# A change to a kernel

A Trainium2 kernel in raw Bass. Each change is traced through the code before it is run; then its result is given, and at the end why.

## The inputs

From the reference program:

~~~python
kernel_name = 'mk_xattn_ffn_d2_seqx_r8_ca89b7'
~~~

The reference program's inputs, by name, type and shape:

~~~text
x: float32 [64, 128, 128]
fside_BxSxS_0: float32 [64, 128, 128]
ctx_1024: float32 [64, 120, 128]
L0_xattn_Wq: float32 [128, 128]
L0_xattn_bq: float32 [128]
L0_xattn_Wk: float32 [128, 128]
L0_xattn_bk: float32 [128]
L0_xattn_Wv: float32 [128, 128]
L0_xattn_bv: float32 [128]
L0_xattn_Wp: float32 [128, 128]
L0_xattn_bp: float32 [128]
L0_ffn_wqkv: float32 [24, 128]
L0_ffn_w1: float32 [8, 704, 128]
L0_ffn_w2: float32 [8, 128, 352]
L1_xattn_W_q: float32 [128, 128]
L1_xattn_b_q: float32 [128]
L1_xattn_W_k: float32 [128, 128]
L1_xattn_b_k: float32 [128]
L1_xattn_W_v: float32 [128, 128]
L1_xattn_b_v: float32 [128]
L1_xattn_W_o: float32 [128, 128]
L1_xattn_b_o: float32 [128]
L1_ffn_Wg: float32 [8, 128]
L1_ffn_bg: float32 [8]
L1_ffn_W1: float32 [8, 64, 128]
L1_ffn_W2: float32 [8, 128, 64]
~~~

## The kernel

This version passes the check below. Parts that the changes do not touch are left out, as marked.

~~~python
import concourse.bass as bass
from concourse import mybir
from contextlib import ExitStack, contextmanager
import numpy as np
F32 = mybir.dt.float32
BF16 = mybir.dt.bfloat16
I32 = mybir.dt.int32
ACT = mybir.ActivationFunctionType
ALU = mybir.AluOpType
AX = mybir.AxisListType
B, S, D = 64, 128, 128
H, DH = 16, 8
SC = 120
E = 8
GB = 4
NG = B // GB
EPS = 1e-5
# ... lines 18 to 21 left out
ROW_STEP = 5
# ... lines 23 to 28 stand in the diff
V_PAIR = 3 * (DH + 1)
# ... lines 30 to 38 left out
    def sem(name):
        held.append(nc.alloc_semaphore(tag + name))
        return held[-1]
# ... lines 42 to 44 left out
class Group:
    def __init__(self, pair, par):
        self.pair, self.par = pair, par
    def __add__(self, k):
        t = self.par + k
        return Group(self.pair + t // 2 if t // 2 else self.pair, t % 2)
    @property
    def n(self):
        return self.pair * 2 + self.par
    @property
    def exists(self):
        return not isinstance(self.pair, int) or 0 <= self.n < NG
def wait(eng, sem, value):
    if isinstance(value, int) and value <= 0:
        return
    eng.wait_ge(sem, value)
# ... lines 61 to 68 left out
def attention_layer(nc, x_in, x_out, side_t_in, ctx_in, ctx_t_in, layer, consts, route, stacks, ys=None, expert_w=None,
                    head=None):
    first = layer == 0
# ... lines 72 to 80 left out
    ident, ident_bf, wq, wk, wv, wo, bq, bk, bv_bc, bo_bc, half_neg = consts
    q_scr = nc.dram_tensor(tag + "q_rows", (2, 2, NPART, NPART, DH, H, 2, S), BF16, kind="Internal").ap()
    k_scr = nc.dram_tensor(tag + "k_rows", (2, 2, NPART, DH, H, 2, NK), BF16, kind="Internal").ap()
    NX = 6 if first else 7
    if first:
        jobs = [
            (0, 2, "MT", 2), (1, 0, "KP", 0), (1, 2, "OB", 1), (2, 0, "XT", 0), (2, 1, "AT", 0), (2, 2, "QP", 0),
            (3, 0, "OP", 0), (4, 1, "VP", 0), (5, 0, "MT", 0), (5, 1, "OB", 0),
            (4, 0, "RC", 0), (6, 1, "RX", 0), (7, 0, "RQ", 0),]
# ... lines 90 to 96 stand in the diff
            ("job", 0), ("scores", 0), ("max", 0), ("scores", 1), ("job", 1), ("max", 1), ("values", 0),
            ("values", 1), ("scores", 2), ("max", 2), ("scores", 3), ("job", 2), ("max", 3),]
# ... lines 99 to 102 left out
    def job_group(u, place, name, b):
# ... lines 104 to 109 left out
        if name == "VP":
# ... lines 111 to 122 stand in the diff
    total = 0
# ... lines 124 to 126 left out
    def job_no(g, k):
        if isinstance(g.pair, int):
            return peeled[g.n] + sum(job_runs(g, j) for j in jobs[:k])
# ... lines 130 to 135 stand in the diff
        pb = lambda name, shape, dt=F32: c.enter_context(nc.psum_tensor(tag + name, shape, dt))
        sem = c.enter_context(phase_semaphores(nc, tag))
        two = lambda f: [f(0), f(1)]
        x_t = [sb(f"x{i}", [S, GB, D]) for i in range(NX)]
        ctx_t = two(lambda p: sb(f"ctx{p}", [SC, GB, D])) if first else None
        ctx_T = two(lambda p: sb(f"ctx_T{p}", [D, GB, SC])) if first else None
        stats = sb("stats", [S, GB, 6])
        mv = sb("mv", [S, GB, 2])
        rstd = sb("rstd", [S, GB])
        xn = sb("xn", [S, GB, D])
        xnT = sb("xnT", [D, GB * S])
# ... lines 147 to 169 left out
        x_loaded = two(lambda p: sem(f"x_loaded{p}"))
# ... lines 171 to 174 left out
        stored = two(lambda p: sem(f"stored{p}"))
# ... lines 176 to 181 left out
        aggregated, rstd_ready, normed = sem("aggregated"), sem("rstd_ready"), sem("normed")
        stats_ready, eps_added = sem("stats_ready"), sem("eps_added")
        misc_filled, misc_emptied = sem("misc_filled"), two(lambda p: sem(f"misc_emptied{p}"))
# ... lines 185 to 203 left out
        def emptied(eng, gj, name, b=0):
            n = job_done(gj, name, b) - 1
            if n >= 0:
# ... lines 207 to 214 stand in the diff
            def load_x(gl):
# ... lines 216 to 219 left out
                sp.dma_start(x_t[gl.n % NX][:], x_in[gl.n]).then_inc(x_loaded[q], 16)
# ... lines 221 to 244 left out
            def step(g):
                p, g1, g2, g3, g4, gm = g.par, g + 1, g + 2, g + 3, g + 4, g + -1
                if first and g.n == 1:
# ... lines 248 to 255 stand in the diff
                    if g.exists:
                        wait_apart(sp, sc_filled, sc_no(g, 4 * pr + 4, 0), passed)
                def scratch_free(gs, pr):
                    if gs.exists:
                        wait(sp, st_loaded[gs.par][pr], (gs.pair + 1) * 16 * 2 * NPART)
# ... lines 261 to 337 left out
        def _(pool):
# ... lines 339 to 409 left out
                    def deviation():
                        wait(pool, aggregated, g3.n + 1)
                        nc.gpsimd.tensor_scalar(rstd[:], mv[:, :, 1], EPS, None, ALU.add).then_inc(eps_added, 1)
                        wait(pool, eps_added, g3.n + 1)
                        nc.gpsimd.tensor_tensor(rstd[:], rstd[:], half_neg[:], ALU.pow).then_inc(rstd_ready, 1)
# ... lines 415 to 438 left out
            run_steps(pool, step, LAST_STEP)
# ... lines 440 to 446 stand in the diff
                _, _, name, b = job
                gj = g + job_group(*job)
                act.wait_ge(misc_filled, job_no(g, k) + 1)
                misc, bank_emptied = misc_banks[job_no(g, k) % 2], misc_emptied[job_no(g, k) % 2]
                n0 = KEYS[0]
                by_batch = lambda n: misc[:, 0:GB * n].rearrange("r (b s) -> r b s", b=GB)
# ... lines 453 to 458 left out
                elif name == "KP":
                    wait(act, k_split, gj.n)
                    wait(act, k_written, gj.n * 32)
                    for dst in (kf[:], k_parts[:, 0, :, 0:n0]):
                        ins = nc.scalar.activation(dst, by_batch(n0), ACT.Identity, bias=bk, scale=1.0)
                elif name == "MT":
                    pr = b // 2
                    if (gj + -1).exists:
                        act.wait_ge(shift_loaded[(gj + -1).par][pr], ((gj + -1).pair + 1) * 32)
                    ins = nc.scalar.copy(mT[pr][:], misc[0:4 * H, 0:S // 2].bitcast(BF16))
                elif name == "XT":
                    ins = nc.scalar.copy(xnT[:], misc[:])
                elif name == "AT":
# ... lines 472 to 477 stand in the diff
                for r in range(2):
                    act.dma_start(q_st[gj.par][SHIFT_ROW + r:SHIFT_ROW + r + 1, pr],
                                  mT[pr][r * 2 * H:(r + 1) * 2 * H, :]).then_inc(shift_loaded[gj.par][pr], 16)
            def cast_context(g2):
                act.wait_ge(ctx_T_loaded[g2.par], (g2.pair + 1) * 16)
                wait(act, k_split, g2.n)
# ... lines 484 to 519 left out
        def _(dve):
# ... lines 521 to 538 left out
            def evac(g, k, job):
# ... lines 540 to 555 left out
                elif name == "OB":
# ... lines 557 to 562 left out
                    dve.wait_ge(recip_ready, gj.n * 2 + b + 1)
                    for quarter in range(2):
                        at = (1 - quarter) * (DH + 1)
                        last = nc.vector.tensor_tensor(
                            att[:, 2 * b:2 * b + 2].rearrange("q b (t r a) d -> q a (b t) r d", t=2, a=2)[:, quarter],
                            o_v[:, :, :, at:at + DH], rden[:, quarter].unsqueeze(3).to_broadcast([S, 4, 4, DH]), ALU.mult)
# ... lines 569 to 574 stand in the diff
                    nc.vector.tensor_tensor(out_t[gj.par][:].rearrange("s b d -> s (b d)"), misc[:],
                                            x_t[gj.n % NX][:].rearrange("s b d -> s (b d)"), ALU.add).then_inc(bank_emptied, 1)
            def statistics(g3, part):
                if part == 0:
                    if first:
                        dve.wait_ge(x_loaded[g3.par], (g3.pair + 1) * 16)
                    else:
                        dve.wait_ge(routed_added[1][g3.par], (g3.pair + 1) * 16)
                    wait(dve, aggregated, g3.n)
                if part < 2:
                    for b in range(2 * part, 2 * part + 2):
                        nc.vector.bn_stats(stats[:, b], x_t[g3.n % NX][:, b]).then_inc(stats_ready, 1)
                else:
                    wait_apart(dve, stats_ready, (g3.n + 1) * GB, passed)
                    if first:
                        wait(dve, normed, g3.n)
                    for b in range(GB):
                        last = nc.vector.bn_aggr(mv[:, b], stats[:, b])
                    last.then_inc(aggregated, 1)
            def normalise(g3, part):
                if part == 0:
                    dve.wait_ge(rstd_ready, g3.n + 1)
                    wait(dve, misc_filled, job_done(g3 + -1, "XT"))
                for b in range(2 * part, 2 * part + 2):
                    last = nc.vector.tensor_scalar(xn[:, b], x_t[g3.n % NX][:, b], mv[:, b, 0:1], rstd[:, b:b + 1],
                                                   ALU.subtract, ALU.mult)
                if part == 1:
                    last.then_inc(normed, 1)
# ... lines 603 to 652 left out
            def step(g):
# ... lines 654 to 661 left out
                for u in range(UPS):
                    for what, i in UNIT:
# ... lines 664 to 669 left out
                        elif what == "max":
                            if g1.exists:
                                row_maxima(g1, u // 2, (u % 2) * MT_PER_U + i)
# ... lines 673 to 682 stand in the diff
                if first and g.n == -2:
# ... lines 684 to 688 left out
        def _(pe):
            mm = nc.tensor.matmul
            def fill(g, k, job):
# ... lines 692 to 721 left out
                elif name == "AT":
                    emptied(pe, gj, "OB", 1)
                    for j in range(GB):
                        last = nc.tensor.transpose(misc[:, j * S:(j + 1) * S], att[:, j].rearrange("q h d -> q (h d)"), ident[:])
                elif name == "OP":
# ... lines 727 to 732 stand in the diff
# ... lines 733 to 795 left out
def constants(nc, c, w_attn, b_attn, b_rows, wqkv_t, route):
    sb = lambda name, shape, dt=F32: c.enter_context(nc.sbuf_tensor("C_" + name, shape, dt))
    ident, ident_bf, half_neg = sb("ident", [128, 128]), sb("ident_bf", [128, 128], BF16), sb("half_neg", [S, GB])
    w, bias, bias_bc = sb("w", [D, 8, D]), sb("bias", [D, 4]), sb("bias_bc", [S, 4, D])
    route.ident, route.half_neg = ident, half_neg
    route.before, route.ones, route.wT = sb("before", [128, 128], BF16), sb("ones", [128, 128], BF16), sb("wT", [D, 3 * E])
    with ExitStack() as p:
        sem = p.enter_context(phase_semaphores(nc, "C_"))
        bias_loaded, cleared, made, steps = (sem(n) for n in ("bias_loaded", "cleared", "made", "steps"))
# ... lines 805 to 812 left out
        def _(pool):
# ... lines 814 to 821 left out
            done(nc.gpsimd.affine_select(out=route.before[:], in_=route.ones[:], compare_op=ALU.is_gt, fill=0.0, base=0,
                                         pattern=[[1, 128]], channel_multiplier=-1))
# ... lines 824 to 827 left out
# ... lines 828 to 833 stand in the diff
        @block.vector
        def _(dve):
            dve.wait_ge(made, 1)
# ... lines 837 to 844 left out
TOP = 2
REGION = TOKENS + S
ROW = D + 4
# ... lines 848 to 856 left out
        self.nc, self.route = nc, route
        self.out_t, self.passed, self.emptied = out_t, passed, emptied
        sb = lambda name, shape, dt=F32: c.enter_context(nc.sbuf_tensor("R_" + name, shape, dt))
        two = lambda f: [f(0), f(1)]
        self.stats, self.mv, self.rstd = sb("stats", [S, GB, 6]), sb("mv", [S, GB, 2]), sb("rstd", [S, GB])
        self.xn = [sb(f"xn{i}", [S, TOP, GB, ROW]) for i in range(XN_RING)]
        self.xnT, self.qkv = sb("xnT", [D, GB * S]), sb("qkv", [S, GB, 3 * E])
        self.products = sb("products", [S, GB, E, E])
        self.exps = sb("exps", [S, GB, E, E])
        self.max, self.sum, self.weighted, self.logits = (sb(n, [S, GB, E]) for n in ("max", "sum", "weighted", "logits"))
        self.top, self.top_i = sb("top", [S, GB, 8]), sb("top_i", [S, GB, 8], mybir.dt.uint32)
        self.idx_f, self.gap, self.e2 = sb("idx_f", [S, GB, TOP]), sb("gap", [S, GB]), sb("e2", [S, GB])
        self.den, self.g0 = sb("den", [S, GB]), sb("g0", [S, GB])
        self.picked, self.picked_pos = sb("picked", [S, GB, TOP, E]), sb("picked_pos", [S, GB, TOP, E])
# ... lines 871 to 885 left out
    def statistics(self, dve, g, part):
        if part == 0:
            self.emptied(dve, g, "OP")
            wait(dve, self.aggregated, g.n)
        if part < 2:
            for b in range(2 * part, 2 * part + 2):
                self.nc.vector.bn_stats(self.stats[:, b], self.out_t[g.par][:, b]).then_inc(self.stats_ready, 1)
        else:
            wait_apart(dve, self.stats_ready, (g.n + 1) * GB, self.passed)
            wait(dve, self.normed, g.n)
            for b in range(GB):
                last = self.nc.vector.bn_aggr(self.mv[:, b], self.stats[:, b])
            last.then_inc(self.aggregated, 1)
    def normalise(self, eng, vec, g):
        eng.wait_ge(self.rstd_ready, g.n + 1)
        wait(eng, self.scattered[g.n % XN_RING][0], g.n // XN_RING * GB * 16)
        rows = self.xn[g.n % XN_RING]
        for b in range(GB):
            last = vec.tensor_scalar(rows[:, 0, b, 0:D], self.out_t[g.par][:, b], self.mv[:, b, 0:1],
                                     self.rstd[:, b:b + 1], ALU.subtract, ALU.mult)
        last.then_inc(self.normed, 1)
# ... lines 907 to 946 left out
    def pick(self, dve, g, part):
        v, picks = self.nc.vector, [S, GB, TOP, E]
        if part == 0:
            self.after(dve, g, "top")
            v.tensor_tensor(self.gap[:], self.top[:, :, 1], self.top[:, :, 0], ALU.subtract).then_inc(self.gap_ready, 1)
            for b in range(GB):
                last = v.max_index(self.top_i[:, b], self.top[:, b], self.logits[:, b])
            self.made(last)
        elif part == 1:
            self.after(dve, g, "top_index")
            self.made(v.tensor_copy(self.idx_f[:], self.top_i[:, :, 0:TOP]))
            self.after(dve, g, "index")
            self.made(v.tensor_tensor(self.picked[:], self.route.iota_e[:].unsqueeze(1).unsqueeze(1).to_broadcast(picks),
                                      self.idx_f[:].unsqueeze(3).to_broadcast(picks), ALU.is_equal))
        else:
            self.after(dve, g, "picked")
            v.tensor_tensor(self.hits[:], self.picked[:, :, 0], self.picked[:, :, 1], ALU.add).then_inc(self.hits_ready, 1)
    def form_slots(self, dve, g, part):
        v, picks = self.nc.vector, [S, GB, TOP, E]
# ... lines 966 to 989 left out
        links = [0]
        def link(ins):
            links[0] += 1
            ins.then_inc(r.table_order, 1)
            dve.wait_ge(r.table_order, links[0])
# ... lines 995 to 1025 left out
        mm = self.nc.tensor.matmul
# ... lines 1027 to 1046 left out
    def deviation(self, pool, g):
        wait(pool, self.normed, g.n)
        wait_apart(pool, self.aggregated, g.n + 1, self.passed)
        self.nc.gpsimd.tensor_scalar(self.rstd[:], self.mv[:, :, 1], EPS, None, ALU.add).then_inc(self.eps_added, 1)
        wait_apart(pool, self.eps_added, g.n + 1, self.passed)
        self.nc.gpsimd.tensor_tensor(self.rstd[:], self.rstd[:], self.route.half_neg[:], ALU.pow).then_inc(self.rstd_ready, 1)
# ... lines 1053 to 1073 left out
        two = lambda name, columns: [c.enter_context(nc.sbuf_tensor(f"{name}{p}", [128, columns], BF16)) for p in range(2)]
# ... lines 1075 to 1083 left out
class Route:
    def __init__(self, nc, c, xs):
        sb = lambda name, shape, dt=F32: c.enter_context(nc.sbuf_tensor("route_" + name, shape, dt))
        sem = c.enter_context(phase_semaphores(nc, "route_"))
        self.consts_loaded, self.w1_loaded, self.w2_loaded = sem("consts_loaded"), sem("w1_loaded"), sem("w2_loaded")
        self.zeroed, self.ends_ready, self.table_order = sem("zeroed"), sem("ends_ready"), sem("table_order")
# ... lines 1090 to 1095 stand in the diff
        self.iota_t, self.iota_ti = sb("iota_t", [S, TILE_COLUMNS]), sb("iota_ti", [S, TILE_COLUMNS], I32)
# ... lines 1097 to 1100 left out
def expert_tiles(nc, ys, route, stacks):
    xs, tile_row, tile_expert = route.xs, route.tile_row, route.tile_expert
    with ExitStack() as c:
        sb = lambda name, shape, dt=F32: c.enter_context(nc.sbuf_tensor("M_" + name, shape, dt))
        pb = lambda name, shape, dt=F32: c.enter_context(nc.psum_tensor("M_" + name, shape, dt))
        sem = c.enter_context(phase_semaphores(nc, "M_"))
        two = lambda f: [f(0), f(1)]
        ident = route.ident
        W1, W2 = 2 * FP, FC * D
        w1_all, w2_all = stacks.w1(), stacks.w2()
        NX, NY, NW, PIECES = 6, 4, 3, 16
        w1 = [sb(f"w1_{i}", [D, W1]) for i in range(NW)]
        w2 = [sb(f"w2_{i}", [128, W2]) for i in range(NW)]
        x_t = [sb(f"x{i}", [S, ROW]) for i in range(NX)]
# ... lines 1115 to 1120 left out
        x_loaded = [sem(f"x_loaded{i}") for i in range(NX)]
        x_turned, xT_ready, a_done, g_done, silu_ready, hT_ready, y_done, y_ready, w1_ready, w2_ready = (sem(n) for n in
            ("x_turned", "xT_ready", "a_done", "g_done", "silu_ready", "hT_ready", "y_done", "y_ready", "w1_ready", "w2_ready"))
        y_stored = [sem(f"y_stored{i}") for i in range(NY)]
        block = c.enter_context(nc.Block())
        def has(t):
            return 0 <= t < TILES
# ... lines 1128 to 1208 left out
        def _(dve):
# ... lines 1210 to 1215 left out
            def step(t):
# ... lines 1217 to 1230 left out
                if has(ty):
                    p = ty % 2
                    dve.wait_ge(y_done, ty + 1)
                    wait(dve, y_stored[ty % NY], ty // NY * 16)
                    nc.vector.tensor_scalar(y_t[ty % NY][:], ps_y[p][:, 0:D], x_t[ty % NX][:, D:D + 1], None,
                                            ALU.mult).then_inc(y_ready, 1)
            run(step)
# ... lines 1238 to 1243 stand in the diff
        sem = c.enter_context(phase_semaphores(nc, "F0_"))
# ... lines 1245 to 1417 stand in the diff
            def add_up(g, b):
                if b == 0:
                    pe.wait_ge(gated, (g + 1) * CH)
                    wait(pe, summed, g - 1)
                for j in range(CH):
                    last = nc.tensor.matmul(ps_y[g % 2][:, b * D:(b + 1) * D], hg[g % 2][:, j, b * S:(b + 1) * S], w2T[:, j],
                                            start=(j == 0), stop=(j == CH - 1))
# ... lines 1425 to 1443 stand in the diff
                        add_up(g - 1, 2 + j)
            run(step)
        @block.scalar
        def _(act):
            def gelu(g, j):
                n = g * CH + j
                act.wait_ge(hidden, n + 1)
                wait(act, gated, n - NH + 1)
# ... lines 1452 to 1477 stand in the diff
            run(step)
# ... lines 1479 to 1490 stand in the diff
                    dve.wait_ge(spread_loaded[g % NGB], (g // NGB + 1) * 32)
# ... lines 1492 to 1529 stand in the diff
                        gate(g, 2 + j)
                gy = g - 1
                if has(gy):
                    dve.wait_ge(y_done, gy + 1)
# ... lines 1534 to 1538 left out
def encoder(nc, a, out):
    x1, x3 = (nc.dram_tensor(n, (NG, S, GB, D), F32, kind="Internal").ap() for n in ("x1", "x3"))
# ... lines 1541 to 1543 left out
        route, stacks = Route(nc, c, xs), Stacks(nc, c)
# ... lines 1545 to 1548 left out
        head = AdapterHead(nc, c, route, x3, a["wg_t"], a["bg"], a["W1_t"], a["W2_t"])
# ... lines 1550 to 1590 left out
~~~

## The check

Each version is built for the chip and then run in the instruction-level simulator with its race detector on. The run must end, and the outputs must be finite and agree with the reference within bounds. A version can fail by a data race, a semaphore race, a deadlock, NaN or inf, wrong values, a read of memory that it has not written, or a refusal by the build. The simulator fills memory that was never written with NaN and refuses most reads of bytes that still belong to an earlier tile.

## Change 1, to the kernel above

~~~diff
--- before.py
+++ after.py
@@ -23,6 +23,8 @@
 BLOCK_ROWS = NPART * DH
 TERM_TOP = ROW_STEP * (BLOCK_ROWS - 1) + NPART
 SHIFT_ROW = 120
+HEAD_GROUPS = 2
+HEAD_JOBS = ("FX", "FL", "FG")
 STACK_ROWS = SHIFT_ROW + 2
 HALF = H // 2
 PAIRS = H // 2
@@ -90,7 +92,8 @@
     else:
         jobs = [
             (0, 0, "QP", 0), (0, 0, "VP", 0), (0, 1, "MT", 2), (1, 0, "KP", 0), (2, 0, "OB", 1), (3, 0, "AT", 0), (4, 0, "OP", 0),
-            (5, 1, "MT", 0), (6, 0, "OB", 0), (7, 0, "XT", 0),]
+            (5, 1, "MT", 0), (6, 0, "OB", 0), (7, 0, "XT", 0),
+            (2, 1, "FX", 0), (3, 1, "FL", 0), (4, 0, "FX", 1), (5, 0, "FL", 1), (6, 1, "FG", 0), (0, 0, "FG", 1)]
     jobs.sort()
     if first:
         UNIT = [
@@ -111,12 +114,18 @@
             return 1 if first else 0
         if name == "RC":
             return -2
+        if name in HEAD_JOBS:
+            return 0
         if name in ("AT", "OP", "RX", "RQ"):
             return -1
         if name == "OB":
             return -1 if u < 3 else 0
         return 1 if u >= 2 else 0
+    def head_step(name, b):
+        return Group(0, 0) + (NG if (name, b) == ("FG", 1) else NG - 1)
     def job_runs(g, job):
+        if job[2] in HEAD_JOBS:
+            return g.n == head_step(*job[2:]).n
         return (g + job_group(*job)).exists
     NJ = len(jobs)
     peeled = {}
@@ -130,6 +139,8 @@
         return g.n * NJ + (peeled[LOOP0] - LOOP0 * NJ + k)
     def job_done(gj, name, b=0):
         k = [j[2:] for j in jobs].index((name, b))
+        if name in HEAD_JOBS:
+            return job_no(head_step(name, b), k) + 1
         return job_no(gj + -job_group(*jobs[k]), k) + 1 if gj.exists else 0
     with ExitStack() as c:
         sb = lambda name, shape, dt=F32: c.enter_context(nc.sbuf_tensor(tag + name, shape, dt))
@@ -207,8 +218,8 @@
                 eng.wait_ge(misc_emptied[n % 2], n // 2 + 1)
         if first:
             rt = Router(nc, c, route, sem, out_t, passed, emptied)
-        ON_ACT = ("QP", "KP", "MT", "RX", "RQ", "RC") + (("XT", "AT") if first else ())
-        ON_DVE = ("VP", "OB", "OP") + (() if first else ("XT", "AT"))
+        ON_ACT = ("QP", "KP", "MT", "RX", "RQ", "RC", "FX", "FG") + (("XT", "AT") if first else ())
+        ON_DVE = ("VP", "OB", "OP") + (() if first else ("XT", "AT", "FL"))
         block = c.enter_context(nc.Block())
         @block.sync
         def _(sp):
@@ -248,8 +259,12 @@
                     zero_spare_rows()
                 if first and g.n == NG:
                     load_expert_weights()
-                if not first and g.n == NG - 1:
+                if not first and g.n == NG - 2:
                     head.load(sp, stored)
+                if not first and g.n == NG:
+                    for k in range(HEAD_GROUPS):
+                        emptied(sp, gm, "FG", k)
+                        head.send_gates(sp, k)
                 if first and g3.exists:
                     load_ctx(g3)
                 def free(pr):
@@ -440,7 +455,11 @@
             if first:
                 rt.scattering_done(pool)
             else:
-                head.deviation(pool)
+                head.deviation(pool, 0)
+                head.deviation(pool, 1)
+                head.form_gates(pool, 0)
+                head.deviation(pool, 2)
+                head.form_gates(pool, 1)
         @block.scalar
         def _(act):
             def evac(g, k, job):
@@ -472,6 +491,10 @@
                     ins = nc.scalar.copy(attT[:], misc[:])
                 elif name in ("RX", "RQ", "RC"):
                     ins = rt.take(act, gj, name, misc)
+                elif name == "FX":
+                    ins = nc.scalar.copy(head.xnT[b][:], by_batch(S))
+                elif name == "FG":
+                    ins = nc.scalar.copy(head.gateT[b][:], misc[0:E * GB, 0:S])
                 ins.then_inc(bank_emptied, 1)
             def send_shifts(gj, pr):
                 emptied(act, gj, "MT", 2 * pr)
@@ -569,6 +592,10 @@
                     last.then_inc(bank_emptied, 1)
                 elif name == "AT":
                     nc.vector.tensor_copy(attT[:], misc[:]).then_inc(bank_emptied, 1)
+                elif name == "FL":
+                    head.add_bias(dve, b, misc[:, 0:GB * E].rearrange("s (b e) -> s b e", b=GB)).then_inc(bank_emptied, 1)
+                    emptied(dve, gj, "FL", b)
+                    head.pick(dve)
                 elif name == "OP":
                     dve.wait_ge(res_ready, gj.n + 1)
                     wait(dve, stored[gj.par], gj.pair * 16)
@@ -673,10 +700,18 @@
                             between(g, u, i)
                     if u % 4 == 3 and g1.exists:
                         shift_parts(g1, u // 4)
-                    if not first and (g.n, u) == (NG, 2):
-                        head.statistics(dve)
-                    if not first and (g.n, u) == (NG, 4):
-                        head.normalise(dve)
+                    if not first and (g.n, u) == (NG - 1, 0):
+                        head.statistics(dve, 0)
+                    if not first and (g.n, u) == (NG - 1, 1):
+                        head.normalise(dve, 0)
+                        head.statistics(dve, 1)
+                    if not first and (g.n, u) == (NG - 1, 3):
+                        dve.wait_ge(misc_filled, job_done(g, "FX", 0))
+                        head.normalise(dve, 1)
+                        head.statistics(dve, 2)
+                    if not first and (g.n, u) == (NG - 1, 7):
+                        dve.wait_ge(misc_filled, job_done(g, "FX", 1))
+                        head.normalise(dve, 2)
                     if first and (g.n, u) == (NG, 4):
                         rt.normalise(dve, nc.vector, g + -1)
                         rt.copy_rows(dve, nc.vector, g + -1)
@@ -727,6 +762,18 @@
                     emptied(pe, gj, "AT")
                     for j in range(GB):
                         last = mm(misc[:, j * D:(j + 1) * D], attT[:, j * S:(j + 1) * S], wo[:], start=True, stop=True)
+                elif name == "FX":
+                    pe.wait_ge(head.normed, b + 1)
+                    for j in range(GB):
+                        last = nc.tensor.transpose(misc[:, j * S:(j + 1) * S], head.xn[:, j], ident[:])
+                elif name == "FL":
+                    pe.wait_ge(head.loaded, 16 * 4)
+                    emptied(pe, gj, "FX", b)
+                    for j in range(GB):
+                        last = mm(misc[:, j * E:(j + 1) * E], head.xnT[b][:, j], head.wgT[:], start=True, stop=True)
+                elif name == "FG":
+                    pe.wait_ge(head.gates_ready, b + 1)
+                    last = nc.tensor.transpose(misc[0:E * GB, 0:S], head.gate_e[b][:].rearrange("s e b -> s (e b)"), ident[:])
                 last.then_inc(misc_filled, 1)
             def scores(g, u, i):
                 b, hf, p = u // 2, u % 2, g.par
@@ -828,6 +875,8 @@
             done(nc.gpsimd.iota(route.iota_ti[:], pattern=[[S, TILE_COLUMNS]], base=0, channel_multiplier=1))
             done(nc.gpsimd.tensor_copy(route.iota_t[:], route.iota_ti[:]))
             done(nc.gpsimd.iota(route.row_i[:], pattern=[[S * GB, TOP], [1, GB]], base=0, channel_multiplier=GB))
+            nc.gpsimd.memset(route.euler[:], float(np.e))
+            nc.gpsimd.memset(route.neg_one[:], -1.0)
             done(nc.gpsimd.memset(route.zeros[:], 0.0))
             done(nc.gpsimd.iota(route.zeros[:, :, D + 1].bitcast(I32), pattern=[[S, E]], base=TOKENS * TOP,
                                 channel_multiplier=1))
@@ -1090,6 +1139,7 @@
         self.xs = xs
         self.count, self.region0 = sb("count", [S, E]), sb("region0", [S, E])
         self.iota_e, self.iota_ei = sb("iota_e", [S, E]), sb("iota_ei", [S, E], I32)
+        self.euler, self.neg_one = sb("euler", [S, GB]), sb("neg_one", [S, GB])
         self.row_i = sb("row_i", [S, TOP, GB], I32)
         self.tile_row, self.tile_expert = sb("tile_row", [S, TILE_COLUMNS], I32), sb("tile_expert", [S, TILE_COLUMNS], I32)
         self.end_row, self.zeros = sb("end_row", [1, E], I32), sb("zeros", [S, E, ROW])
@@ -1238,6 +1288,7 @@
 R = 64
 ER = E * R
 SCALING = 2.0
+X_RING = 4
 class AdapterHead:
     def __init__(self, nc, c, route, x_v, wg_t, bg, W1_t, W2_t):
         sb = lambda name, shape, dt=F32: c.enter_context(nc.sbuf_tensor("F_" + name, shape, dt))
@@ -1245,173 +1296,201 @@
         two = lambda f: [f(0), f(1)]
         self.nc, self.route, self.x_v = nc, route, x_v
         self.weights = wg_t, bg, W1_t, W2_t
+        self.gate_rows = nc.dram_tensor("F_gate_rows", (2, E, GB * S), F32, kind="Internal").ap()
         self.bg_bc = sb("bg_bc", [S, E])
         self.wgT, self.w1T, self.w2T = sb("wgT", [D, E]), sb("w1T", [D, ER]), sb("w2T", [128, ER // 128, D])
-        self.x_t = two(lambda p: sb(f"x{p}", [S, GB, D]))
+        self.x_t = [sb(f"x{i}", [S, GB, D]) for i in range(X_RING)]
         self.stats, self.mv, self.rstd, self.xn = (sb("stats", [S, GB, 6]), sb("mv", [S, GB, 2]), sb("rstd", [S, GB]),
                                                    sb("xn", [S, GB, D]))
-        self.loaded, self.x_loaded = sem("loaded"), two(lambda p: sem(f"x_loaded{p}"))
+        self.xnT = two(lambda p: sb(f"xnT{p}", [D, GB, S]))
+        self.lg, self.top = sb("lg", [S, GB, E]), sb("top", [S, GB, 8])
+        self.top_i, self.idx_f = sb("top_i", [S, GB, 8], mybir.dt.uint32), sb("idx_f", [S, GB, TOP])
+        self.diff, self.e2, self.den = sb("diff", [S, GB]), sb("e2", [S, GB]), sb("den", [S, GB])
+        self.gates, self.oh = sb("gates", [S, GB, TOP]), sb("oh", [S, GB, TOP, E])
+        self.gate_e = two(lambda p: sb(f"gate_e{p}", [S, E, GB]))
+        self.gateT = two(lambda p: sb(f"gateT{p}", [E * GB, S]))
+        self.spread = two(lambda p: sb(f"spread{p}", [128, ER // 128, GB * S]))
+        self.loaded, self.x_loaded = sem("loaded"), [sem(f"x_loaded{i}") for i in range(X_RING)]
         self.stats_ready, self.aggregated, self.eps_added, self.rstd_ready, self.normed = (sem(n) for n in (
             "stats_ready", "aggregated", "eps_added", "rstd_ready", "normed"))
+        self.order, self.pool_order, self.picked, self.gates_ready = (sem(n) for n in ("order", "pool_order", "picked", "gates_ready"))
+        self.gate_written = two(lambda p: sem(f"gate_written{p}"))
+        self.spread_loaded = two(lambda p: sem(f"spread_loaded{p}"))
+        self.links, self.pool_links = [0], [0]
     def load(self, sp, stored):
         wg_t, bg, W1_t, W2_t = self.weights
-        for p in range(2):
-            sp.wait_ge(stored[p], 16)
-            sp.dma_start(self.x_t[p][:], self.x_v[p]).then_inc(self.x_loaded[p], 16)
+        for i in range(X_RING):
+            sp.wait_ge(stored[i % 2], (i // 2 + 1) * 16)
+            sp.dma_start(self.x_t[i][:], self.x_v[i]).then_inc(self.x_loaded[i], 16)
         sp.dma_start(self.wgT[:], wg_t).then_inc(self.loaded, 16)
         sp.dma_start(self.bg_bc[:], bg.unsqueeze(0).to_broadcast([S, E])).then_inc(self.loaded, 16)
         sp.dma_start(self.w1T[:], W1_t).then_inc(self.loaded, 16)
         sp.dma_start(self.w2T[:], W2_t).then_inc(self.loaded, 16)
-    def statistics(self, dve):
-        dve.wait_ge(self.x_loaded[0], 16)
+    def statistics(self, dve, g):
+        dve.wait_ge(self.x_loaded[g % X_RING], (g // X_RING + 1) * 16)
+        wait(dve, self.rstd_ready, g)
         for j in range(GB):
-            self.nc.vector.bn_stats(self.stats[:, j], self.x_t[0][:, j]).then_inc(self.stats_ready, 1)
-        dve.wait_ge(self.stats_ready, GB)
+            self.nc.vector.bn_stats(self.stats[:, j], self.x_t[g % X_RING][:, j]).then_inc(self.stats_ready, 1)
+        dve.wait_ge(self.stats_ready, (g + 1) * GB)
         for j in range(GB):
             last = self.nc.vector.bn_aggr(self.mv[:, j], self.stats[:, j])
         last.then_inc(self.aggregated, 1)
-    def deviation(self, pool):
-        pool.wait_ge(self.aggregated, 1)
+    def deviation(self, pool, g):
+        pool.wait_ge(self.aggregated, g + 1)
+        wait(pool, self.normed, g)
         self.nc.gpsimd.tensor_scalar(self.rstd[:], self.mv[:, :, 1], EPS, None, ALU.add).then_inc(self.eps_added, 1)
-        pool.wait_ge(self.eps_added, 1)
+        pool.wait_ge(self.eps_added, g + 1)
         self.nc.gpsimd.tensor_tensor(self.rstd[:], self.rstd[:], self.route.half_neg[:], ALU.pow).then_inc(self.rstd_ready, 1)
-    def normalise(self, dve):
-        dve.wait_ge(self.rstd_ready, 1)
+    def normalise(self, dve, g):
+        dve.wait_ge(self.rstd_ready, g + 1)
         for j in range(GB):
-            last = self.nc.vector.tensor_scalar(self.xn[:, j], self.x_t[0][:, j], self.mv[:, j, 0:1], self.rstd[:, j:j + 1],
+            last = self.nc.vector.tensor_scalar(self.xn[:, j], self.x_t[g][:, j], self.mv[:, j, 0:1], self.rstd[:, j:j + 1],
                                                 ALU.subtract, ALU.mult)
         last.then_inc(self.normed, 1)
+    def link(self, dve, ins):
+        self.links[0] += 1
+        ins.then_inc(self.order, 1)
+        dve.wait_ge(self.order, self.links[0])
+    def pool_link(self, pool, ins):
+        self.pool_links[0] += 1
+        ins.then_inc(self.pool_order, 1)
+        pool.wait_ge(self.pool_order, self.pool_links[0])
+    def add_bias(self, dve, g, logits):
+        wait(dve, self.gates_ready, g)
+        return self.nc.vector.tensor_tensor(self.lg[:], logits, self.bg_bc[:].unsqueeze(1).to_broadcast([S, GB, E]), ALU.add)
+    def pick(self, dve):
+        v_, picks = self.nc.vector, [S, GB, TOP, E]
+        for j in range(GB):
+            last = v_.max(self.top[:, j], self.lg[:, j])
+        self.link(dve, last)
+        v_.tensor_tensor(self.diff[:], self.top[:, :, 1], self.top[:, :, 0], ALU.subtract)
+        for j in range(GB):
+            last = v_.max_index(self.top_i[:, j], self.top[:, j], self.lg[:, j])
+        self.link(dve, last)
+        self.link(dve, v_.tensor_copy(self.idx_f[:], self.top_i[:, :, 0:TOP]))
+        v_.tensor_tensor(self.oh[:], self.route.iota_e[:].unsqueeze(1).unsqueeze(1).to_broadcast(picks),
+                         self.idx_f[:].unsqueeze(3).to_broadcast(picks), ALU.is_equal).then_inc(self.picked, 1)
+    def form_gates(self, pool, g):
+        p_, gates, oh, picks = self.nc.gpsimd, self.gates, self.oh, [S, GB, TOP, E]
+        pool.wait_ge(self.picked, g + 1)
+        self.pool_link(pool, p_.tensor_tensor(self.e2[:], self.route.euler[:], self.diff[:], ALU.pow))
+        self.pool_link(pool, p_.tensor_scalar(self.den[:], self.e2[:], 1.0, None, ALU.add))
+        self.pool_link(pool, p_.tensor_tensor(gates[:, :, 0], self.den[:], self.route.neg_one[:], ALU.pow))
+        self.pool_link(pool, p_.tensor_tensor(gates[:, :, 1], self.e2[:], gates[:, :, 0], ALU.mult))
+        self.pool_link(pool, p_.tensor_tensor(oh[:], oh[:], gates[:].unsqueeze(3).to_broadcast(picks), ALU.mult))
+        p_.tensor_tensor(self.gate_e[g % 2][:].rearrange("s e b -> s b e"), oh[:, :, 0], oh[:, :, 1], ALU.add).then_inc(
+            self.gates_ready, 1)
+    def spread_rows(self, sp, g, spread, spread_loaded):
+        for k in range(2):
+            sp.dma_start(spread[k * R:(k + 1) * R],
+                         self.gate_rows[g % 2].rearrange("(j k) n -> k j n", k=2)[k].unsqueeze(0).to_broadcast(
+                             [R, ER // 128, GB * S])).then_inc(spread_loaded, 16)
+    def send_gates(self, sp, g):
+        sp.dma_start(self.gate_rows[g % 2].rearrange("e (b s) -> (e b) s", b=GB), self.gateT[g % 2][:]).then_inc(
+            self.gate_written[g % 2], 16)
+        sp.wait_ge(self.gate_written[g % 2], (g // 2 + 1) * 16)
+        self.spread_rows(sp, g, self.spread[g], self.spread_loaded[g])
 def adapter_layer(nc, x_v, o_v, head):
     CH = ER // 128
     NXT, NH, NGB = 4, 3, 3
-    gate_rows = nc.dram_tensor("F_gate_rows", (2, E, GB * S), F32, kind="Internal").ap()
     with ExitStack() as c:
         sb = lambda name, shape, dt=F32: c.enter_context(nc.sbuf_tensor("F_" + name, shape, dt))
         pb = lambda name, shape, dt=F32: c.enter_context(nc.psum_tensor("F_" + name, shape, dt))
         sem = c.enter_context(phase_semaphores(nc, "F_"))
         two = lambda f: [f(0), f(1)]
         ident, half_neg = head.route.ident, head.route.half_neg
-        euler, neg_one = sb("euler", [S, GB]), sb("neg_one", [S, GB])
-        iota_e, iota_ei = sb("iota_e", [S, E]), sb("iota_ei", [S, E], I32)
-        bg_bc, wgT, w1T, w2T, x_t = head.bg_bc, head.wgT, head.w1T, head.w2T, head.x_t
+        wgT, w1T, w2T, x_t = head.wgT, head.w1T, head.w2T, head.x_t
         res_t = two(lambda p: sb(f"res{p}", [S, GB, D]))
-        stats, mv, rstd, xn = head.stats, head.mv, head.rstd, head.xn
+        mv, rstd, xn = head.mv, head.rstd, head.xn
         neg_mean, shift = sb("neg_mean", [S, GB]), sb("shift", [S, GB])
-        xnT = [sb(f"xnT{i}", [D, GB, S]) for i in range(NXT)]
-        lg, top = sb("lg", [S, GB, E]), sb("top", [S, GB, 8])
-        top_i, idx_f = sb("top_i", [S, GB, 8], mybir.dt.uint32), sb("idx_f", [S, GB, TOP])
-        diff, e2, den = sb("diff", [S, GB]), sb("e2", [S, GB]), sb("den", [S, GB])
-        gates = sb("gates", [S, GB, TOP])
-        oh = sb("oh", [S, GB, TOP, E])
-        gate_e = two(lambda p: sb(f"gate_e{p}", [S, E, GB]))
-        gateT = two(lambda p: sb(f"gateT{p}", [E * GB, S]))
-        spread = [sb(f"spread{i}", [128, CH, GB * S]) for i in range(NGB)]
+        xnT = head.xnT + [sb(f"xnT{i}", [D, GB, S]) for i in range(2, NXT)]
+        gate_e, gateT = head.gate_e, head.gateT
+        spread = head.spread + [sb("spread2", [128, CH, GB * S])]
         h_t = [sb(f"h{i}", [128, GB * S]) for i in range(NH)]
         hg = two(lambda p: sb(f"hg{p}", [128, CH, GB * S]))
         out_t = two(lambda p: sb(f"out{p}", [S, GB, D]))
         ps_x, ps_l, ps_g = pb("ps_x", [D, GB, S]), pb("ps_l", [S, GB, E]), pb("ps_g", [E * GB, 512])
         ps_h = [pb(f"ps_h{i}", [128, 512]) for i in range(NH)]
         ps_y = two(lambda p: pb(f"ps_y{p}", [S, 512]))
-        loaded, cleared, made, order, pool_order = head.loaded, sem("cleared"), sem("made"), sem("order"), sem("pool_order")
         x_loaded, (res_loaded, stored) = head.x_loaded, (two(lambda p: sem(f"{n}{p}")) for n in ("res_loaded", "stored"))
-        stats_ready, aggregated, eps_added = head.stats_ready, head.aggregated, head.eps_added
-        rstd_ready, normed = head.rstd_ready, head.normed
-        gate_written, spread_loaded = two(lambda p: sem(f"gate_written{p}")), [sem(f"spread_loaded{i}") for i in range(NGB)]
-        (x_turned, xT_ready, logits_done, picked, gates_ready, gate_turned, gateT_ready, hidden, gelu_ready, gated, y_done,
+        aggregated, rstd_ready, normed = head.aggregated, head.rstd_ready, head.normed
+        picked, gates_ready, gate_written = head.picked, head.gates_ready, head.gate_written
+        spread_loaded = head.spread_loaded + [sem("spread_loaded2")]
+        (x_turned, xT_ready, logits_done, bias_added, gate_turned, gateT_ready, hidden, gelu_ready, gated, y_done,
          summed) = (sem(n) for n in (
-            "x_turned", "xT_ready", "logits_done", "picked", "gates_ready", "gate_turned", "gateT_ready", "hidden", "gelu_ready",
+            "x_turned", "xT_ready", "logits_done", "bias_added", "gate_turned", "gateT_ready", "hidden", "gelu_ready",
             "gated", "y_done", "summed"))
         block = c.enter_context(nc.Block())
         def has(g):
             return 0 <= g < NG
+        def fresh(g):
+            return HEAD_GROUPS <= g < NG
+        def past(g):
+            return g - HEAD_GROUPS
         def run(step):
-            for g in range(-4, NG + 2):
+            for g in range(-2, NG + 2):
                 step(g)
         @block.sync
         def _(sp):
             def step(g):
-                gx, gs, gm = g + 5, g + 2, g - 2
-                if has(gx) and gx >= 2:
-                    sp.wait_ge(normed, gx - 1)
-                    sp.dma_start(x_t[gx % 2][:], x_v[gx]).then_inc(x_loaded[gx % 2], 16)
+                gx, gs, gm = g + 6, g + 2, g - 2
+                if has(gx) and gx >= X_RING:
+                    sp.wait_ge(normed, gx - X_RING + 1)
+                    sp.dma_start(x_t[gx % X_RING][:], x_v[gx]).then_inc(x_loaded[gx % X_RING], 16)
                 if has(g):
                     wait(sp, summed, g - 1)
                     sp.dma_start(res_t[g % 2][:], x_v[g]).then_inc(res_loaded[g % 2], 16)
                 if has(gm):
                     sp.wait_ge(summed, gm + 1)
                     sp.dma_start(o_v[gm], out_t[gm % 2][:]).then_inc(stored[gm % 2], 16)
-                if has(gs):
-                    sp.wait_ge(gateT_ready, gs + 1)
-                    if has(gs - 2):
-                        sp.wait_ge(spread_loaded[(gs - 2) % NGB], ((gs - 2) // NGB + 1) * 32)
-                    sp.dma_start(gate_rows[gs % 2].rearrange("e (b s) -> (e b) s", b=GB), gateT[gs % 2][:]).then_inc(
+                if fresh(gs):
+                    sp.wait_ge(gateT_ready, past(gs) + 1)
+                    sp.wait_ge(spread_loaded[(gs - 2) % NGB], ((gs - 2) // NGB + 1) * 32)
+                    sp.dma_start(head.gate_rows[gs % 2].rearrange("e (b s) -> (e b) s", b=GB), gateT[gs % 2][:]).then_inc(
                         gate_written[gs % 2], 16)
                     sp.wait_ge(gate_written[gs % 2], (gs // 2 + 1) * 16)
                     wait(sp, gated, (gs - NGB + 1) * CH)
-                    for k in range(2):
-                        sp.dma_start(spread[gs % NGB][k * R:(k + 1) * R],
-                                     gate_rows[gs % 2].rearrange("(j k) n -> k j n", k=2)[k].unsqueeze(0).to_broadcast(
-                                         [R, CH, GB * S])).then_inc(spread_loaded[gs % NGB], 16)
+                    head.spread_rows(sp, gs, spread[gs % NGB], spread_loaded[gs % NGB])
             run(step)
             for p in range(2):
                 sp.wait_ge(stored[p], NG // 2 * 16)
         @block.gpsimd
         def _(pool):
-            nc.gpsimd.iota(iota_ei[:], pattern=[[1, E]], base=0, channel_multiplier=0).then_inc(cleared, 1)
-            pool.wait_ge(cleared, 1)
-            nc.gpsimd.tensor_copy(iota_e[:], iota_ei[:]).then_inc(made, 1)
-            nc.gpsimd.memset(euler[:], float(np.e)).then_inc(cleared, 1)
-            nc.gpsimd.memset(neg_one[:], -1.0).then_inc(cleared, 1)
-            pool.wait_ge(cleared, 3)
-            pool.wait_ge(made, 1)
-            links = [0]
-            def link(ins):
-                links[0] += 1
-                ins.then_inc(pool_order, 1)
-                pool.wait_ge(pool_order, links[0])
             def step(g):
                 g3, g4 = g + 3, g + 4
-                if has(g4) and g4 > 0:
+                if has(g4) and g4 > HEAD_GROUPS:
                     pool.wait_ge(aggregated, g4 + 1)
-                    wait(pool, normed, g4)
+                    pool.wait_ge(normed, g4)
                     nc.gpsimd.tensor_scalar(neg_mean[:], mv[:, :, 0], -1.0, None, ALU.mult)
-                    link(nc.gpsimd.tensor_scalar(rstd[:], mv[:, :, 1], EPS, None, ALU.add))
-                    link(nc.gpsimd.tensor_tensor(rstd[:], rstd[:], half_neg[:], ALU.pow))
+                    head.pool_link(pool, nc.gpsimd.tensor_scalar(rstd[:], mv[:, :, 1], EPS, None, ALU.add))
+                    head.pool_link(pool, nc.gpsimd.tensor_tensor(rstd[:], rstd[:], half_neg[:], ALU.pow))
                     nc.gpsimd.tensor_tensor(shift[:], neg_mean[:], rstd[:], ALU.mult).then_inc(rstd_ready, 1)
-                if has(g3):
-                    picks = [S, GB, TOP, E]
-                    pool.wait_ge(picked, g3 + 1)
-                    wait(pool, gate_turned, g3 - 1)
-                    link(nc.gpsimd.tensor_tensor(e2[:], euler[:], diff[:], ALU.pow))
-                    link(nc.gpsimd.tensor_scalar(den[:], e2[:], 1.0, None, ALU.add))
-                    link(nc.gpsimd.tensor_tensor(gates[:, :, 0], den[:], neg_one[:], ALU.pow))
-                    link(nc.gpsimd.tensor_tensor(gates[:, :, 1], e2[:], gates[:, :, 0], ALU.mult))
-                    link(nc.gpsimd.tensor_tensor(oh[:], oh[:], gates[:].unsqueeze(3).to_broadcast(picks), ALU.mult))
-                    nc.gpsimd.tensor_tensor(gate_e[g3 % 2][:].rearrange("s e b -> s b e"), oh[:, :, 0], oh[:, :, 1],
-                                            ALU.add).then_inc(gates_ready, 1)
+                if fresh(g3):
+                    wait(pool, gate_turned, past(g3) - 1)
+                    head.form_gates(pool, g3)
             run(step)
         @block.tensor
         def _(pe):
             def turn_x(g):
                 pe.wait_ge(normed, g + 1)
-                wait(pe, xT_ready, g)
+                wait(pe, xT_ready, past(g))
                 for j in range(GB):
                     last = nc.tensor.transpose(ps_x[:, j], xn[:, j], ident[:])
                 last.then_inc(x_turned, 1)
             def logits(g):
-                if g == 0:
-                    pe.wait_ge(loaded, 16 * 4)
-                pe.wait_ge(xT_ready, g + 1)
-                wait(pe, picked, g)
+                pe.wait_ge(xT_ready, past(g) + 1)
+                wait(pe, bias_added, past(g))
                 for j in range(GB):
                     last = nc.tensor.matmul(ps_l[:, j], xnT[g % NXT][:, j], wgT[:], start=True, stop=True)
                 last.then_inc(logits_done, 1)
             def turn_gates(g):
                 pe.wait_ge(gates_ready, g + 1)
-                wait(pe, gateT_ready, g)
+                wait(pe, gateT_ready, past(g))
                 nc.tensor.transpose(ps_g[:, 0:S], gate_e[g % 2][:].rearrange("s e b -> s (e b)"), ident[:]).then_inc(gate_turned, 1)
             def hide(g, j):
                 n = g * CH + j
+                if j == 0:
+                    wait(pe, xT_ready, past(g) + 1)
                 wait(pe, gelu_ready, n - NH + 1)
                 nc.tensor.matmul(ps_h[n % NH][:], w1T[:, j * 128:(j + 1) * 128], xnT[g % NXT][:].rearrange("d b s -> d (b s)"),
                                  start=True, stop=True).then_inc(hidden, 1)
@@ -1425,19 +1504,19 @@
                 if b == GB - 1:
                     last.then_inc(y_done, 1)
             def step(g):
-                if has(g + 3):
+                if fresh(g + 3):
                     turn_x(g + 3)
                 for j in range(2):
                     if has(g):
                         hide(g, j)
-                if has(g + 3):
+                if fresh(g + 3):
                     logits(g + 3)
                 for j in range(2):
                     if has(g - 1):
                         add_up(g - 1, j)
                     if has(g):
                         hide(g, 2 + j)
-                    if j == 0 and has(g + 2):
+                    if j == 0 and fresh(g + 2):
                         turn_gates(g + 2)
                 for j in range(2):
                     if has(g - 1):
@@ -1452,26 +1531,25 @@
                 nc.scalar.activation(h_t[n % NH][:], ps_h[n % NH][:], ACT.Gelu).then_inc(gelu_ready, 1)
             def step(g):
                 g2, g3, g4 = g + 2, g + 3, g + 4
-                if has(g3):
-                    act.wait_ge(x_turned, g3 + 1)
+                if fresh(g3):
+                    act.wait_ge(x_turned, past(g3) + 1)
                     wait(act, hidden, (g3 - NXT + 1) * CH)
                     nc.scalar.copy(xnT[g3 % NXT][:], ps_x[:]).then_inc(xT_ready, 1)
                 for j in range(2):
                     if has(g):
                         gelu(g, j)
-                if has(g4) and g4 > 0:
+                if has(g4) and g4 > HEAD_GROUPS:
                     act.wait_ge(rstd_ready, g4 + 1)
-                    act.wait_ge(x_turned, g4)
+                    act.wait_ge(x_turned, past(g4))
                     for j in range(GB):
-                        last = nc.scalar.activation(xn[:, j], x_t[g4 % 2][:, j], ACT.Identity, bias=shift[:, j:j + 1],
+                        last = nc.scalar.activation(xn[:, j], x_t[g4 % X_RING][:, j], ACT.Identity, bias=shift[:, j:j + 1],
                                                     scale=rstd[:, j:j + 1])
                     last.then_inc(normed, 1)
                 if has(g):
                     gelu(g, 2)
-                if has(g2):
-                    act.wait_ge(gate_turned, g2 + 1)
-                    if has(g2 - 2):
-                        act.wait_ge(gate_written[g2 % 2], g2 // 2 * 16)
+                if fresh(g2):
+                    act.wait_ge(gate_turned, past(g2) + 1)
+                    act.wait_ge(gate_written[g2 % 2], g2 // 2 * 16)
                     nc.scalar.copy(gateT[g2 % 2][:], ps_g[:, 0:S]).then_inc(gateT_ready, 1)
                 if has(g):
                     gelu(g, 3)
@@ -1479,12 +1557,6 @@
         @block.vector
         def _(dve):
             v_ = nc.vector
-            dve.wait_ge(made, 1)
-            links = [0]
-            def link(ins):
-                links[0] += 1
-                ins.then_inc(order, 1)
-                dve.wait_ge(order, links[0])
             def gate(g, j):
                 n = g * CH + j
                 if j == 0:
@@ -1492,38 +1564,19 @@
                     wait(dve, y_done, g - 1)
                 dve.wait_ge(gelu_ready, n + 1)
                 v_.tensor_tensor(hg[g % 2][:, j], h_t[n % NH][:], spread[g % NGB][:, j], ALU.mult).then_inc(gated, 1)
-            def statistics(g):
-                dve.wait_ge(x_loaded[g % 2], (g // 2 + 1) * 16)
-                wait(dve, rstd_ready, g)
-                for j in range(GB):
-                    v_.bn_stats(stats[:, j], x_t[g % 2][:, j]).then_inc(stats_ready, 1)
-                dve.wait_ge(stats_ready, (g + 1) * GB)
-                for j in range(GB):
-                    last = v_.bn_aggr(mv[:, j], stats[:, j])
-                last.then_inc(aggregated, 1)
             def pick(g):
-                dve.wait_ge(logits_done, g + 1)
-                wait(dve, gates_ready, g)
-                link(v_.tensor_tensor(lg[:], ps_l[:], bg_bc[:].unsqueeze(1).to_broadcast([S, GB, E]), ALU.add))
-                for j in range(GB):
-                    last = v_.max(top[:, j], lg[:, j])
-                link(last)
-                v_.tensor_tensor(diff[:], top[:, :, 1], top[:, :, 0], ALU.subtract)
-                for j in range(GB):
-                    last = v_.max_index(top_i[:, j], top[:, j], lg[:, j])
-                link(last)
-                link(v_.tensor_copy(idx_f[:], top_i[:, :, 0:TOP]))
-                picks = [S, GB, TOP, E]
-                v_.tensor_tensor(oh[:], iota_e[:].unsqueeze(1).unsqueeze(1).to_broadcast(picks),
-                                 idx_f[:].unsqueeze(3).to_broadcast(picks), ALU.is_equal).then_inc(picked, 1)
+                dve.wait_ge(logits_done, past(g) + 1)
+                head.add_bias(dve, g, ps_l[:]).then_inc(bias_added, 1)
+                dve.wait_ge(bias_added, past(g) + 1)
+                head.pick(dve)
             def step(g):
                 g3, g4 = g + 3, g + 4
-                if has(g4) and g4 > 0:
-                    statistics(g4)
+                if has(g4) and g4 > HEAD_GROUPS:
+                    head.statistics(dve, g4)
                 for j in range(2):
                     if has(g):
                         gate(g, j)
-                if has(g3):
+                if fresh(g3):
                     pick(g3)
                 for j in range(2):
                     if has(g):
~~~

### Trace

1. Hunks in order.
- Constants `HEAD_GROUPS = 2` and `HEAD_JOBS`.
- Six jobs (FX, FL, FG for b = 0, 1) added to the layer-1 list.
- `job_group`, `head_step`, `job_runs` and `job_done` learn them; `ON_ACT`/`ON_DVE` assign their evacuations.
- SP: `head.load` moves to step NG-2; at step NG it waits for FG and calls `send_gates`.
- Pool tail: three `deviation`, two `form_gates`.
- ACT, DVE and PE branches for FX, FL, FG on the two `misc` banks; DVE statistics/normalise at steps (15, u=0, 1, 3, 7).
- `euler`, `neg_one` move to `Route`.
- `AdapterHead` gains xnT, gate and spread buffers, `gate_rows`, semaphores and methods.
- `adapter_layer` starts at step -2; groups 0 and 1 skip turning, logits and gates; counters use `past(g)`; the x ring grows to 4.

2. Numbering of jobs. NG = 64/4 = 16. `head_step` gives `Group(0, 0) + 15` = pair 7, par 1, n 15; FG 1 gives pair 8, par 0, n 16. `job_no` sums `job_runs(g, j)` over earlier jobs, so at step 15 the five head jobs are counted and at step 16 FG 1. Would `g.n * NJ`, with NJ now 16, break a symbolic step? That branch needs a non-integer pair. Layer 1 indexes Python lists with `x_t[g.n % NX]`, NX = 7, which a pair variable could hardly serve, so the steps appear unrolled. `run_steps` is left out; the printed indexing points to integers.

3. Places. FX at (2,1), (4,0); FL at (3,1), (5,0); FG at (6,1), (0,0). Places 0 and 1 were already in use in this list, and (0,0) already held QP and VP, so several jobs share a place. At step 16 QP and VP do not exist, so FG 1 goes first.

4. The load. `sp.wait_ge(stored[i % 2], (i // 2 + 1) * 16)`: i = 0, 1 want 16; i = 2, 3 want 32. Could group 4's store fill the 32 early? OP writes `out_t` only after `wait(dve, stored[gj.par], gj.pair * 16)`, so group 4's store follows completion of group 2's. The order holds.

5. Chain at step 15. DVE after u=0: statistics(0), x_loaded[0] 16, aggregated 1. Pool: rstd_ready 1. DVE after u=1: normalise(0), normed 1, then statistics(1), whose `wait(dve, rstd_ready, 1)` is met; aggregated 2. PE at (2,1): FX 0 waits normed 1. Pool deviation(1) waits aggregated 2, normed 1. ACT copies xnT[0]. FL 0 waits loaded 64 and FX emptied. DVE adds the bias, waits for its own increment, picks: picked 1. After u=3: misc_filled of FX 0 protects xn, then rstd_ready 2, normalise(1), statistics(2), which needs rstd_ready 2 and gives aggregated 3. Pool form_gates(0): gates_ready 1; deviation(2): aggregated 3, normed 2. FX 1, FL 1 with gates_ready 1 before lg, diff and oh are overwritten. FG 0 takes gates_ready 1; form_gates(1) takes picked 2; normalise(2) at u=7 takes FX 1 filled and rstd_ready 3; FG 1 takes gates_ready 2. No cycle inside the head.

6. Can Pool reach its tail in time? DVE blocks at (15, 1) until Pool has finished every step. If Pool waited in step 15 or 16 for later DVE work, there would be a cycle. Its printed work, `deviation` for g3, has ended by step 12. Attention output is normalised from PSUM, which Pool cannot read. `res_ready` may be Pool's; its lines are left out, and x_t holds a ring of 7, so that work has no visible need of late OP jobs. The deciding lines are not printed; this stays the main risk.

7. mv reuse. normalise(g) reads mv, then bn_aggr for g+1 overwrites it, both on DVE, whose queue is strict FIFO, with the drained pipeline and waits on `rstd_ready` and `stats_ready` between. Pool's read of mv precedes rstd_ready. No reader is left behind.

8. Operands. FX: four fp32 transposes of [128,128] fill 512 columns, one bank; the copy's view is [128,4,128], matching xnT. FL: four [S, 8] outputs, each `start=True, stop=True`; clearing bits leaves earlier columns' data. FG: [S,32] turned to [32,128], and ACT reads `misc[0:E * GB, 0:S]`. Pool works on SBUF only. Shapes are legal.

9. Constants. The memsets of euler and neg_one have no increment. Their first reader is Pool at least two phases later, same partitions and so the same Q7 cores, with `done(...)` work after them. `route.iota_e` already serves layer 0. Nothing is unwritten.

10. SP at step 16. FG k emptied, then gateT to gate_rows[k], gate_written[k] 16, then two spreads, 32 on spread_loaded[k]. FG depends on no step-16 SP transfer that is printed. A DMA that reads gate_rows follows its completion wait.

11. Adapter counters, first trips. Step -2: SP gx = 4, normed 1, slot 0 free. Step -1: turn_x(2) wants normed 3, which the head gave; x_turned 1; xT_ready 1; logits(2); bias_added 1; picked 3; gates_ready 3. statistics(3): x_loaded[3] 16, rstd_ready 3; Pool aggregated 4, normed 3; ACT normalises 3 after x_turned 1, so xn is free. Step 0: turn_gates(2) on gates_ready 3, gateT copy after gate_written[0] 16, SP waits spread_loaded[0] 32 before overwriting gate_rows[0], then gate_written[0] 32. Agreed.

12. Removed order: hide(0) no longer follows logits(0) in this block. For g = 0, 1 xnT comes from the earlier phase; for g = 2, `wait(pe, xT_ready, past(g) + 1)` wants 1. Slot reuse: g3 = 4 waits hidden 4, slot 0. gate_e: g3 = 4 waits gate_turned 1, turn of 2. Spread slot 0 for group 3 waits gated 4. Middle, g = 8: hide wants xT_ready 7 = groups 2 to 8. Last: gx = 15 at step 9, slot 3, normed 12; turn_x(15) at step 12 wants xT_ready 13, groups 2 to 14. Counts close.

13. Link counters. `links` and `pool_links` persist with their semaphores, which are allocated by the head under `F0_`; Pool stands at 10 after two gate formations and step -1 begins with 11 and 12. Names F_xnT2/3 and F_spread2 do not collide with F_xnT0/1 and F_spread0/1.

14. Space. The head grows by 4 KiB (x), 4 KiB (xnT), 16 KiB (spread) and under 2 KiB of small tiles, now alive in other phases. Their totals are not printed, so no sum can be formed; this is a second open risk.

15. Weighing. No fault follows from the printed lines. The riskiest new access is normalise(1) overwriting `head.xn` while FX 0 reads it; `dve.wait_ge(misc_filled, job_done(g, "FX", 0))` closes it. Remaining doubts are an unseen Pool wait (deadlock) and space. The forecast is a pass.

Verdict before the run: it passes the check (chance of passing: 75 in 100).

### Result

The version passed the check. It also gave the right result on a Trainium2 chip.

## Why change 1 passed

A near version failed with a data race:

~~~text
RaceCondition: Single-core race (core 0)
READ(F_gateT1) without proper synchronization with prior op WRITE(F_gateT1) which is Activation instruction #1553, but this READ is only synchronized with Activation instructions through #1550. The current op is SDMA packets on HWDGE queue of SP (qSPDynamicHW) engines 0,1,2,3,4,5,6,7,8,9,10,11,12,13,14,15 (#935 on engine 0).
Prior Instruction I-27931 : ACT TensorCopy wait:S[L1_misc_filled]>=163 out=[dt.float32@F_gateT1_set:[[128, 32], [1, 128]]] in=[dt.float32@L1_misc0_set:[[512, 32], [1, 128]]]  update:S[L1_misc_emptied0]++1
[cut]
~~~

From that version to this one:

~~~diff
--- before.py
+++ after.py
@@ -122,7 +122,9 @@
             return -1 if u < 3 else 0
         return 1 if u >= 2 else 0
+    def head_step(name, b):
+        return Group(0, 0) + (NG if (name, b) == ("FG", 1) else NG - 1)
     def job_runs(g, job):
         if job[2] in HEAD_JOBS:
-            return g.n == (NG if job[2:] == ("FG", 1) else NG - 1)
+            return g.n == head_step(*job[2:]).n
         return (g + job_group(*job)).exists
     NJ = len(jobs)
@@ -138,4 +140,6 @@
     def job_done(gj, name, b=0):
         k = [j[2:] for j in jobs].index((name, b))
+        if name in HEAD_JOBS:
+            return job_no(head_step(name, b), k) + 1
         return job_no(gj + -job_group(*jobs[k]), k) + 1 if gj.exists else 0
     with ExitStack() as c:
@@ -260,5 +264,5 @@
                 if not first and g.n == NG:
                     for k in range(HEAD_GROUPS):
-                        emptied(sp, Group(0, 0) + (NG if k else NG - 1), "FG", k)
+                        emptied(sp, gm, "FG", k)
                         head.send_gates(sp, k)
                 if first and g3.exists:
~~~

The easiest place to break was SP's read of `gateT[1]` in `send_gates`. ACT's FG 1 copy writes it in step 16, one step past the last real group.

In the near version SP called `emptied` with `Group(0, 0) + NG`, whose n is 16. `exists` demands `0 <= self.n < NG`, so `job_done` took its `else 0`. `emptied` then computed n = -1, failed `if n >= 0` and issued no wait. FG 0, with group 15, still got its wait.

The message names that pair: an SP DMA reads `F_gateT1`, written by ACT #1553, with ordering only through #1550 (likely FG 0's copy). The writer waits for `L1_misc_filled` 163, so it is job 162 on misc bank 0.

This version returns `job_no(head_step(name, b), k) + 1` before the `exists` test. The message puts that count at 163 (the lines that fill `peeled` are not printed), so n = 162, and a wait for `misc_emptied[0]` at 162 // 2 + 1 = 82, which that copy's increment supplies. The group passed, now `gm`, no longer matters for head jobs. `job_runs` uses the same `head_step`, so schedule and wait agree.

The rule comes from the code: a done-count of 0 means no wait. The message shows the resulting race.

The trace in hindsight. The forecast was right, but the deciding point was passed over. Step 10 says "FG k emptied" without evaluating `job_done` for FG 1, where only the new `HEAD_JOBS` branch gives the right count; in the near version the group's `exists` removed the wait. Step 2 had computed `head_step` n 16 and did not carry it there. Step 15 names `head.xn` as the riskiest access; that wait is sound, but it is not where the near version broke.

Steps 2 and 6 rest on left-out lines (`run_steps`, `res_ready`), as does "two phases later" in step 9, since the phase order in `encoder` is not printed. Step 14 left the space total open. The pass settles the deadlock and space doubts for the build and simulator, and the chip run gave the right result.

To carry over. When a job is scheduled in a step outside the range of real groups, evaluate the helper that turns it into a wait for that very step, and check that an existence test does not return 0 and drop the wait.
